# A change to a kernel

A Trainium2 kernel in raw Bass. Each change is traced through the code before it is run; then its result is given, and at the end why.

## The inputs

From the reference program:

~~~python
kernel_name = 'mk_xattn_ffn_d1_seqx_r4_0d354f'
~~~

The reference program's inputs, by name, type and shape:

~~~text
x: float32 [4, 512, 256]
ctx_1024: float32 [4, 512, 256]
mask_Bx1x1xS2_ff0: float32 [4, 1, 1, 512]
L0_xattn_W_Q: float32 [16, 256, 64]
L0_xattn_W_K: float32 [16, 256, 64]
L0_xattn_W_V: float32 [16, 256, 64]
L0_xattn_W_O: float32 [16, 64, 256]
L0_xattn_b_Q: float32 [16, 64]
L0_xattn_b_K: float32 [16, 64]
L0_xattn_b_V: float32 [16, 64]
L0_xattn_b_O: float32 [256]
L0_ffn_shared_w1: float32 [512, 256]
L0_ffn_shared_w2: float32 [256, 512]
L0_ffn_expert_w1: float32 [8, 512, 256]
L0_ffn_expert_w2: float32 [8, 256, 512]
L0_ffn_router_w: float32 [8, 256]
L0_ffn_ln_gamma: float32 [256]
L0_ffn_ln_beta: float32 [256]
~~~

## The kernel

This version passes the check below. Parts that the changes do not touch are left out, as marked.

~~~python
from contextlib import ExitStack
import concourse.bass as bass
from concourse import mybir
F32 = mybir.dt.float32
F32R = mybir.dt.float32r
U32 = mybir.dt.uint32
I32 = mybir.dt.int32
ALU = mybir.AluOpType
ACT = mybir.ActivationFunctionType
AX = mybir.AxisListType
P = 128
B, S, D = 4, 512, 256
T = B * S
NT = T // P
KT = D // P
H, DH = 16, 64
HP = H // 2
QT = S // P
F = 512
FT = F // P
NE = 8
EPS = 1e-5
# ... lines 23 to 28 left out
S_ALL = P * QT * (QT + 1) // 2
T_UNITS = [[0], [1, 3], [2]]
T_W = [S - P * j for j in range(QT)]
T_OFF = {0: 0, 1: T_W[0], 3: T_W[0] + T_W[1], 2: T_W[0] + T_W[1] + T_W[3]}
def wait_alone(eng, s, value, passed):
    eng.wait_ge(s, value)
    eng.sem_inc(passed, 1)
def attention(nc, ap, zt):
    with ExitStack() as ctx:
        def sb(name, shape, dt=F32):
            return ctx.enter_context(nc.sbuf_tensor(name, shape, dt))
# ... lines 40 to 44 left out
def attention_seen_keys(nc, x, ctx_t, mask, wkqv, bkq_d, ident_d, zt, xh, xl, lowest, future):
    ctx = ExitStack()
    with ctx:
        def sb(name, shape, dt=F32):
            return ctx.enter_context(nc.sbuf_tensor(name, shape, dt))
        def sem(name):
            return ctx.enter_context(nc.semaphore(name))
# ... lines 52 to 54 left out
        ident = sb("ident", [P, P])
# ... lines 56 to 60 left out
        stats = sb("stats", [P, 2, QT, 6])
        mv = sb("mv", [P, 2, QT, 2])
        var_eps = sb("var_eps", [P, 2, QT])
        neg_half = sb("neg_half", [P, QT])
        rstd = sb("rstd", [P, 2, QT])
# ... lines 66 to 72 left out
        NSB = 4
        sc = sb("sc", [P, NSB, S_ALL])
        mx = sb("mx", [P, NSB, QT])
# ... lines 76 to 83 left out
        pps = ctx.enter_context(nc.psum_tensor("pps", [P, 2, 512], F32))
        SB_ = [(0, 0), (0, P), (1, 0), (2, 0)]
# ... lines 86 to 89 left out
        s_zero, s_gp, s_tab, passed = sem("s_zero"), sem("s_gp"), sem("s_tab"), sem("passed")
# ... lines 91 to 98 left out
        C = {s_wkq: 16, s_wv: 16, s_skq: 3, s_sv: 2, s_proj: 3 * B, s_hi: 4 * B, s_lo: 4 * B,
# ... lines 100 to 102 left out
        def at(turn, s, k):
            return turn * C[s] + (C[s] + k)
# ... lines 105 to 108 left out
        def split(index, last=False):
# ... lines 110 to 112 left out
        def projected(index, last=False):
# ... lines 114 to 124 left out
        def schedule(eng, step):
            for k in range(-5, 0):
                step(0, k, False)
            with eng.Fori(0, HP - 1) as hp:
                for k in range(NH):
                    step(hp, k, False)
            for k in range(NH):
                step(HP - 1, k, True)
# ... lines 133 to 152 left out
            def turn(hp, last):
                if not last:
                    sp.wait_ge(s_skq, at(hp, s_skq, C[s_skq]))
                    sp.dma_start(wraw[:, 0:2], wkqv[hp + 1, :, 0:2]).then_inc(s_wkq, 16)
                    sp.wait_ge(s_sv, at(hp, s_sv, C[s_sv]))
                    sp.dma_start(wraw[:, 2], wkqv[hp + 1, :, 2]).then_inc(s_wv, 16)
                for u in range(B):
                    sp.wait_ge(s_za, at(hp, s_za, 2 * u + 2))
                    sp.dma_start(zt[hp, :, u * S:(u + 1) * S], zz[:, u % 2]).then_inc(s_zo[u % 2], 16)
# ... lines 162 to 167 left out
        def _(pool):
# ... lines 169 to 179 left out
            def power(b):
                pool.wait_ge(s_ve, b + 1)
                pool.tensor_tensor(rstd[:, b % 2], var_eps[:, b % 2], neg_half[:], ALU.pow).then_inc(s_rstd, 1)
# ... lines 183 to 216 left out
            def step(turn, k, last_turn):
                if head(k + 2, last_turn):
                    n = k + 2
                    wait_alone(pool, s_rc, at(turn, s_rc, n + 1), passed)
                    for i in range(QT):
                        e = sc[:, n % NSB, S_OFF[i]:S_OFF[i] + S_W[i]]
                        pool.tensor_tensor(e, e, rc[:, n % NSB, i:i + 1].to_broadcast([P, S_W[i]]), ALU.mult).then_inc(s_nrm, 1)
                if not last_turn:
                    if k == 1:
                        split_kq(turn, 1)
                    if k == 4:
                        split_v(turn, 1)
            schedule(pool, step)
        @block.tensor
        def _(pe):
# ... lines 232 to 243 left out
            def project(turn, which, u, last_turn, between=None):
# ... lines 245 to 270 left out
            def scores(turn, n):
# ... lines 272 to 274 left out
                for i in range(QT):
                    bank, col = SB_[i]
# ... lines 277 to 286 left out
            def turn_probs(turn, n, units):
                if 0 in units:
                    pe.wait_ge(s_nrm, at(turn, s_nrm, 4 * n + 4))
                for m in units:
                    tiles = T_UNITS[m]
# ... lines 292 to 311 left out
            def step(turn, k, last_turn):
# ... lines 313 to 330 left out
        def _(act):
# ... lines 332 to 347 left out
            def high(turn, which, u, last_turn):
                n = unit(which, u)
                act.wait_ge(s_proj, at(turn, s_proj, projected(n, last_turn)))
                src = pps[:, n % 2, :]
# ... lines 352 to 354 left out
                elif which == Q_:
                    for s in range(2):
                        rows = slice(s * DH, (s + 1) * DH)
# ... lines 358 to 376 left out
            def z_copy(turn, n):
                u, s = n // 2, n % 2
                rows = slice(s * DH, (s + 1) * DH)
# ... lines 380 to 383 left out
            def step(turn, k, last_turn):
                if k >= 0:
                    probs_high(turn, k)
                if head(k + 2, last_turn):
                    exps(turn, k + 2)
                for which, u in step_projections(k, last_turn):
                    high(turn, which, u, last_turn)
                if k >= 0:
                    z_copy(turn, k)
            schedule(act, step)
        @block.vector
        def _(dve):
# ... lines 396 to 435 left out
            def low(turn, which, u, last_turn):
                n = unit(which, u)
                src = pps[:, n % 2, :]
# ... lines 439 to 442 left out
                elif which == Q_:
                    for s in range(2):
                        rows = slice(s * DH, (s + 1) * DH)
# ... lines 446 to 459 left out
            def masked_max(turn, n):
# ... lines 461 to 463 left out
                for i in range(QT):
                    bank, col = SB_[i]
# ... lines 466 to 470 left out
            def negate_max(turn, n):
# ... lines 472 to 475 left out
                dve.tensor_tensor(lowest[:, u], lowest[:, u], mx[:, n % NSB, :], ALU.min).then_inc(s_low, 1)
            def reciprocal(turn, n):
                dve.wait_ge(s_exp, at(turn, s_exp, 4 * n + 4))
                dve.reciprocal(rc[:, n % NSB, :], rs[:, n % NSB, :]).then_inc(s_rc, 1)
            def probs_low(turn, n, m):
# ... lines 481 to 483 left out
                dve.tensor_tensor(pl[:, n % 2, o:o + w], tps[:, g % 2, 0:w], ph[:, n % 2, o:o + w].bitcast(F32),
                                  ALU.subtract).then_inc(s_pl, 1)
            def z_add(turn, n):
                u, s = n // 2, n % 2
                rows = slice(s * DH, (s + 1) * DH)
                dve.wait_ge(s_zc, at(turn, s_zc, n + 1))
                dve.tensor_tensor(zz[rows, u % 2, :], zps[DH:P, :], zz[rows, u % 2, :], ALU.add).then_inc(s_za, 1)
            def step(turn, k, last_turn):
# ... lines 492 to 512 left out
def attention_all_keys(nc, ap, zt, xh, xl, lowest, future):
    ctx = ExitStack()
    with ctx:
        def sb(name, shape, dt=F32):
            return ctx.enter_context(nc.sbuf_tensor(name, shape, dt))
        def sem(name):
            return ctx.enter_context(nc.semaphore(name))
        ident, ones = sb("ident_a", [P, P]), sb("ones_a", [P, P])
# ... lines 521 to 531 left out
        sc = sb("sc_a", [P, S])
        mx, nm, rs, rc = (sb(n, [P, 1]) for n in ("mx_a", "nm_a", "rs_a", "rc_a"))
        pt = sb("pt", [P, QT, P])
        zz = sb("zz_a", [P, S])
        pps = ctx.enter_context(nc.psum_tensor("pps_a", [P, 3, S], F32))
# ... lines 537 to 541 left out
        a_in, a_gp, a_near, a_count, a_again, passed = (sem(n) for n in (
            "a_in", "a_gp", "a_near", "a_count", "a_again", "a_passed"))
        a_ld, a_kqv, a_copy, a_vt, a_sc, a_vec, a_nm, a_exp, a_p, a_pt, a_ptc, a_z, a_out = (sem(n) for n in (
            "a_ld", "a_kqv", "a_copy", "a_vt", "a_sc", "a_vec", "a_nm", "a_exp", "a_p", "a_pt", "a_ptc", "a_z", "a_out"))
        UNITS = [(s, i) for s in range(2) for i in range(QT)]
        C = {a_ld: 48, a_kqv: 1, a_copy: 3, a_vt: 1, a_sc: 8, a_vec: 63, a_nm: 8, a_exp: 8, a_p: 8, a_pt: 8, a_ptc: 8,
             a_z: 8, a_out: 16}
        block = ctx.enter_context(nc.Block())
        def loops(eng, turn):
            eng.wait_ge(a_again, 1)
# ... lines 552 to 557 left out
        def _(sp):
            sp.dma_start(ident[:], ap["ident"]).then_inc(a_in, 16)
            sp.dma_start(bias[:], ap["bkq"]).then_inc(a_in, 16)
            def turn(hp, b, at):
                sp.wait_ge(a_out, at(a_out, 0))
                sp.dma_start(w[:], ap["wkqv"][hp]).then_inc(a_ld, 16)
                sp.dma_start(mask[:], ap["mask"][b]).then_inc(a_ld, 16)
                sp.dma_start(c[:], ap["ctx_t"].rearrange("p k (b n) -> b p k n", b=B)[b]).then_inc(a_ld, 16)
                sp.wait_ge(a_z, at(a_z, 8))
                sp.wait_ge(a_vec, at(a_vec, C[a_vec]))
                sp.dma_start(zt.rearrange("h p (b n) -> h b p n", b=B)[hp, b], zz[:]).then_inc(a_out, 16)
# ... lines 569 to 581 left out
        def _(pe):
# ... lines 583 to 585 left out
            def turn(hp, b, at):
# ... lines 587 to 598 left out
                for g, (s, i) in enumerate(UNITS):
                    rows = slice(s * DH, (s + 1) * DH)
                    pe.wait_ge(a_z, at(a_z, g))
                    pe.matmul(sps[:], kqv[rows, 1, i * P:(i + 1) * P], kqv[rows, 0, :], start=True, stop=True).then_inc(a_sc, 1)
# ... lines 603 to 612 left out
        def _(act):
            def turn(hp, b, at):
                for g in range(len(UNITS)):
                    act.wait_ge(a_nm, at(a_nm, g + 1))
                    act.activation(sc[:], sc[:], ACT.Exp, bias=nm[:], scale=SCALE, accum_out=rs[:]).then_inc(a_exp, 1)
            loops(act, turn)
        @block.vector
        def _(dve):
            dve.memset(ones[:], 1.0).then_inc(a_near, 1)
            dve.scalar_tensor_tensor(out=near[:], in0=lowest[:], scalar=-W8 * FAR_BELOW, in1=future[:],
                                     op0=ALU.add, op1=ALU.is_lt).then_inc(a_near, 1)
            dve.wait_ge(a_near, 2)
            dve.tensor_reduce(nears[:], near[:].rearrange("p b i -> p (b i)"), AX.X, ALU.add).then_inc(a_near, 1)
# ... lines 626 to 631 left out
            def turn(hp, b, at):
                done = [0]
                def link(ins):
                    done[0] += 1
                    ins.then_inc(a_vec, 1)
                    dve.wait_ge(a_vec, at(a_vec, done[0]))
# ... lines 638 to 642 left out
                for which in (0, 1):
                    dve.tensor_scalar(kqv[:, which, :], pps[:, which, :], bias[:, bass.ds(hp, 1), which], None, ALU.add).then_inc(a_copy, 1)
# ... lines 645 to 647 left out
                for g, (s, i) in enumerate(UNITS):
# ... lines 649 to 658 left out
                    dve.tensor_scalar(nm[:], mx[:], -SCALE, None, ALU.mult).then_inc(a_nm, 1)
                    dve.wait_ge(a_exp, at(a_exp, g + 1))
                    link(dve.reciprocal(rc[:], rs[:]))
                    dve.tensor_scalar(sc[:], sc[:], rc[:], None, ALU.mult).then_inc(a_p, 1)
                    dve.wait_ge(a_pt, at(a_pt, g + 1))
                    dve.tensor_copy(pt[:], tps[:]).then_inc(a_ptc, 1)
                    dve.wait_ge(a_z, at(a_z, g + 1))
                    link(dve.tensor_copy(zz[s * DH:(s + 1) * DH, diag], zps[s * DH:(s + 1) * DH, :]))
                assert done[0] == C[a_vec], done
# ... lines 668 to 673 stand in the diff
            return ctx.enter_context(nc.sbuf_tensor(name, shape, dt))
        keep = {
            "x2": sb("x2", [P, NT, D]),
            "h": sb("h", [P, NT, D]),
            "slot": sb("slot", [P, NT], U32),
            "prob": sb("prob", [P, NT]),
            "expert": sb("expert", [P, NA], I32),
            "ident": sb("ident2", [P, P]),
            "t1": sb("t1", [P, NE + 1, KT, F], F32R),
            "t2": sb("t2", [P, NE + 1, FT, D], F32R),
            "s1": sb("s1", [P, NE + 1, F]),
            "s2": sb("s2", [P, NE + 1, D]),
# ... lines 686 to 688 left out
def route(nc, ap, zt, rows_in, x2, h, slot, prob, expert, ident, t1, t2, s1, s2):
    ctx = ExitStack()
    with ctx:
        def sb(name, shape, dt=F32):
            return ctx.enter_context(nc.sbuf_tensor(name, shape, dt))
        def sem(name):
            return ctx.enter_context(nc.semaphore(name))
        wo = sb("wo", [P, HP, D])
# ... lines 697 to 709 stand in the diff
        rstd = sb("rstd2", [P, QT])
        neg_half = sb("neg_half2", [P, QT])
        numbers = sb("numbers", [P, NA])
        before = sb("before", [P, P])
# ... lines 714 to 719 left out
        ends = sb("ends", [P, 2, NE])
        first = sb("first", [P, NE])
        pos = sb("pos", [P, NT, NE])
        fslot = sb("fslot", [P, NT])
# ... lines 724 to 775 stand in the diff
                pool.sem_inc(s, c)
            pool.memset(zero[:], 0.0).then_inc(r_gp, 1)
            pool.memset(neg_half[:], -0.5).then_inc(r_gp, 1)
            pool.memset(ones[:], 1.0).then_inc(r_gp, 1)
            pool.iota(numbers[:], pattern=[[1, NA]], base=0, channel_multiplier=0,
                      allow_small_or_imprecise_dtypes=True).then_inc(r_gp, 1)
            pool.wait_ge(r_gp, 4)
            pool.affine_select(out=before[:], in_=ones[:], compare_op=ALU.is_gt, fill=0.0, base=0,
# ... lines 784 to 794 stand in the diff
                pool.tensor_tensor(hb, hb, rows[:, 1:2, :].to_broadcast([P, QT, D]), ALU.mult).then_inc(r_hg, 1)
                pool.wait_ge(r_hx, at(b, r_hx, 0))
# ... lines 797 to 837 stand in the diff
            pe.wait_ge(r_bv, 1)
# ... lines 839 to 850 stand in the diff
                pe.wait_ge(r_add, at(b, r_add, 4 * k + 4))
                pe.matmul(wps[:, 0, :], ones[:], wsum[:, k % 2, 0:F], start=True, stop=True)
                pe.matmul(wps[:, 1, 0:D], ones[:], wsum[:, k % 2, F:], start=True, stop=True).then_inc(r_sum, 1)
            def logits(b):
                pe.wait_ge(r_h, at(b, r_h, 1))
                pe.wait_ge(r_hc, at(b, r_hc, 0))
                for kt in range(KT):
                    for t in range(QT):
                        last = pe.transpose(hps[:, kt, t * P:(t + 1) * P], hx[:, t, kt * P:(kt + 1) * P], ident[:])
                last.then_inc(r_ht, 1)
                pe.wait_ge(r_hc, at(b, r_hc, 1))
                pe.wait_ge(r_e, at(b, r_e, 0))
                for t in range(QT):
# ... lines 864 to 877 stand in the diff
            pe.matmul(cps[:, 0], before[:], hot[:], start=True, stop=True)
# ... lines 879 to 959 stand in the diff
                    done[0] += 1
                    ins.then_inc(r_link, 1)
                    dve.wait_ge(r_link, at(b, r_link, done[0]))
                def wide(v):
                    return v.rearrange("p (t o) -> p t o", o=1).to_broadcast([P, QT, NE])
                m, e, below, cand = (small[:, n] for n in range(4))
# ... lines 966 to 973 stand in the diff
                link(dve.reciprocal(pr, es))
                link(dve.tensor_tensor(prob[:].rearrange("p (b t) -> p b t", b=B)[:, b], pr, em, ALU.mult))
                link(dve.tensor_tensor(below, e, wide(em), ALU.is_lt))
                link(dve.scalar_tensor_tensor(out=cand, in0=below, scalar=float(NE), in1=iota, op0=ALU.mult, op1=ALU.add))
# ... lines 978 to 990 stand in the diff
            def link(ins):
                done[0] += 1
                ins.then_inc(r_tail, 1)
                dve.wait_ge(r_tail, done[0])
            rank, total = cps[:, 0], cps[:, 1]
            link(dve.tensor_copy(count[:, 0], total))
            src, dst = 0, 1
            for k in (1, 2, 4, 8):
                link(dve.tensor_copy(count[:, dst, 0:k], count[:, src, 0:k]))
                link(dve.tensor_tensor(count[:, dst, k:], count[:, src, k:], count[:, src, 0:NT - k], ALU.add))
                src, dst = dst, src
# ... lines 1002 to 1013 left out
            link(dve.tensor_tensor(first[:], ends[:, a], first[:], ALU.subtract))
            link(dve.tensor_tensor(pos[:], count[:, src], total, ALU.subtract))
            link(dve.tensor_tensor(pos[:], pos[:], rank, ALU.add))
            link(dve.scalar_tensor_tensor(out=pos[:], in0=first[:].rearrange("p (o n) -> p o n", o=1).to_broadcast([P, NT, NE]),
# ... lines 1018 to 1030 stand in the diff
    with ctx:
        def sb(name, shape, dt=F32):
            return ctx.enter_context(nc.sbuf_tensor(name, shape, dt))
        def ps(name):
            return ctx.enter_context(nc.psum_tensor(name, [P, 2, 512], F32))
        def sem(name):
            return ctx.enter_context(nc.semaphore(name))
        hb = sb("hb", [P, 2, D])
        hh, hl = sb("hh", [P, 2, KT, P], F32R), sb("hl", [P, 2, KT, P], F32R)
        zf = sb("zf", [P, 2, F])
# ... lines 1041 to 1059 stand in the diff
            if not isinstance(j, int) or 2 * j + m >= 0:
                eng.wait_ge(s, j * 2 + (m + 1))
        def after_dma(eng, s, n):
            j, m = n
            if not isinstance(j, int) or 2 * j + m >= 0:
                eng.wait_ge(s[m % 2], j * 16 + 16 * (m // 2 + 1))
        def there(n):
            j, m = n
            return not isinstance(j, int) or 0 <= 2 * j + m < NA
        def number(n):
            return n[0] * 2 + n[1]
        def schedule(eng, step):
            def at(m):
                return lambda k: (0, m + k)
            for m in LEAD:
                step(at(m))
            with eng.Fori(0, BODY) as j:
                for m in (LEAD.stop, LEAD.stop + 1):
                    step(lambda k, m=m: (j, m + k))
            for m in (NA - 2, NA - 1, NA):
                step(at(m))
        block = ctx.enter_context(nc.Block())
        @block.sync
        def _(sp):
# ... lines 1084 to 1089 stand in the diff
                step(lambda k, m=m: (0, m + k))
# ... lines 1091 to 1121 stand in the diff
                return pe.value_load(expert[0:1, bass.ds(number(n), 1)], min_val=0, max_val=NE)
            def step(i):
                n = i(2)
                if there(n):
# ... lines 1126 to 1151 left out
                if there(n):
# ... lines 1153 to 1157 left out
                    for v, j in parts:
                        last = pe.matmul(yps[:, k, 0:D], v[:, k, j, :], t2[:, bass.ds(e, 1), j, :].rearrange("p o n -> p (o n)"),
                                         start=((v, j) == parts[0]), stop=((v, j) == parts[-1]))
                    last.then_inc(f_y, 1)
            schedule(pe, step)
# ... lines 1163 to 1168 stand in the diff
                    after(act, f_ht, n)
                    after(act, f_f, i(0))
                    act.activation(hh[:, k].rearrange("p t n -> p (t n)"), hps[:, k, 0:D], ACT.Copy).then_inc(f_hh, 1)
                n = i(0)
# ... lines 1173 to 1176 left out
                    act.activation(gh[:, k].rearrange("p t n -> p (t n)"), gps[:, k, :], ACT.Copy).then_inc(f_gh, 1)
                n = i(1)
                if there(n):
                    k = n[1] % 2
# ... lines 1181 to 1187 stand in the diff
                return dve.value_load(expert[0:1, bass.ds(number(n), 1)], min_val=0, max_val=NE)
            def step(i):
                n = i(2)
                if there(n):
                    k = n[1] % 2
                    after(dve, f_hh, n)
                    dve.tensor_tensor(hl[:, k].rearrange("p t n -> p (t n)"), hps[:, k, 0:D],
                                      hh[:, k].bitcast(F32).rearrange("p t n -> p (t n)"), ALU.subtract).then_inc(f_hl, 1)
                n = i(1)
                if there(n):
# ... lines 1198 to 1201 left out
                    dve.tensor_tensor(zf[:, k], fps[:, k, :], s1[:, bass.ds(e, 1), :].rearrange("p o n -> p (o n)"), ALU.mult).then_inc(f_z, 1)
                n = i(0)
                if there(n):
                    k = n[1] % 2
                    after(dve, f_gh, n)
                    dve.tensor_tensor(gl[:, k].rearrange("p t n -> p (t n)"), gps[:, k, :],
                                      gh[:, k].bitcast(F32).rearrange("p t n -> p (t n)"), ALU.subtract).then_inc(f_gl, 1)
                n = i(-1)
                if there(n):
                    k = n[1] % 2
                    e = block_expert(n)
                    after(dve, f_y, n)
# ... lines 1214 to 1225 stand in the diff
    import concourse.bacc as _bacc
    from concourse import mybir as _mybir
    from concourse.bass_utils import run_bass_kernel_spmd as _run
    a = {k: _np.asarray(v) for k, v in inputs.items()}
# ... lines 1230 to 1254 left out
    rows_in, rows_out = (nc.dram_tensor(n, (NA * P, D), _mybir.dt.float32, kind="Internal").ap() for n in ("rows_in", "rows_out"))
# ... lines 1256 to 1258 left out
~~~

## The check

Each version is built for the chip and then run in the instruction-level simulator with its race detector on. The run must end, and the outputs must be finite and agree with the reference within bounds. A version can fail by a data race, a semaphore race, a deadlock, NaN or inf, wrong values, a read of memory that it has not written, or a refusal by the build. The simulator fills memory that was never written with NaN and refuses most reads of bytes that still belong to an earlier tile.

## Change 1, to the kernel above

~~~diff
--- before.py
+++ after.py
@@ -668,6 +668,7 @@
             loops(dve, turn)
 NB = NT + NE - 1
 NA = NT + NB
+NS = NT // 2
 def feed_forward(nc, ap, zt, rows_in, rows_out, out):
     with ExitStack() as ctx:
         def sb(name, shape, dt=F32):
@@ -697,13 +698,14 @@
         rows = sb("rows", [P, 3, D])
         wr = sb("wr", [P, KT, NE])
         bv = sb("bv", [P, HP])
-        bvw = sb("bvw", [P, HP, P])
         zs = sb("zs", [P, 2, HP, P])
         hx = sb("hx", [P, QT, D])
         hs = sb("hs", [P, KT, S])
-        ww = sb("ww", [P, 2, KT * F + FT * D])
-        wa = sb("wa", [P, 2, KT * F + FT * D])
+        bvw = hs[:].rearrange("p k (g n) -> p (k g) n", n=P)
+        ww = sb("ww", [P, 3, KT * F + FT * D])
+        wa = sb("wa", [P, KT * F + FT * D])
         wsum = sb("wsum", [P, 2, F + D])
+        over = sb("over", [P, F + D])
         stats = sb("stats2", [P, QT, 6])
         mv = sb("mv2", [P, QT, 2])
         ve = sb("ve2", [P, QT])
@@ -724,52 +726,65 @@
         ended = sb("ended", [P, NB, NE])
         fexp = sb("fexp", [P, NB])
         zero = sb("zero", [P, D])
-        ops = ctx.enter_context(nc.psum_tensor("ops", [P, 2, 512], F32))
+        NO = 3
+        ops = ctx.enter_context(nc.psum_tensor("ops", [P, NO, 512], F32))
         hps = ctx.enter_context(nc.psum_tensor("hps", [P, 2, 512], F32))
         wps = ctx.enter_context(nc.psum_tensor("wps", [P, 2, 512], F32))
-        rps = ctx.enter_context(nc.psum_tensor("rps", [P, QT, NE], F32))
-        cps = ctx.enter_context(nc.psum_tensor("cps", [P, 2, NT, NE], F32))
+        last_ps = ctx.enter_context(nc.psum_tensor("last_ps", [P, 512], F32))
+        rps = last_ps[:, 0:QT * NE].rearrange("p (t e) -> p t e", t=QT)
+        cps = last_ps[:, 256:512].rearrange("p (a t e) -> p a t e", a=2, t=NT)
         r_in, r_gp, r_x, r_bv, r_bo, r_xb, passed, r_fill = (sem(n) for n in (
             "r_in", "r_gp", "r_x", "r_bv", "r_bo", "r_xb", "r_passed", "r_fill"))
         r_z = [sem("r_z0"), sem("r_z1")]
-        r_w = [sem(f"r_w{k}") for k in range(2)]
-        r_abs, r_sgn, r_add, r_sum, r_size, r_big, r_t = (sem(n) for n in (
-            "r_abs", "r_sgn", "r_add", "r_sum", "r_size", "r_big", "r_t"))
+        r_w = [sem(f"r_w{k}") for k in range(3)]
+        r_abs, r_add, r_sum, r_size, r_over, r_div, r_round, r_t = (sem(n) for n in (
+            "r_abs", "r_add", "r_sum", "r_size", "r_over", "r_div", "r_round", "r_t"))
         r_o, r_res, r_dve, r_link, r_ve, r_pow, r_n2, r_hg, r_h, r_ht, r_hc, r_log, r_e, r_ez = (sem(n) for n in (
             "r_o", "r_res", "r_dve", "r_link", "r_ve", "r_pow", "r_n2", "r_hg", "r_h", "r_ht", "r_hc", "r_log", "r_e", "r_ez"))
-        r_hot, r_cnt, r_tail, r_rows, r_sct, r_hx = sem("r_hot"), sem("r_cnt"), sem("r_tail"), sem("r_rows"), sem("r_sct"), sem("r_hx")
-        NNORM, NSOFT = 5 * QT, 8
-        C = {r_z[0]: 32, r_z[1]: 32, r_o: QT, r_res: QT, r_dve: NNORM, r_link: NSOFT, r_ve: 2, r_pow: 2, r_n2: 1, r_hg: 1,
+        r_hot, r_cnt, r_tail, r_rows, r_hx = sem("r_hot"), sem("r_cnt"), sem("r_tail"), sem("r_rows"), sem("r_hx")
+        NNORM, NSOFT = 2 * QT, 8
+        C = {r_z[0]: 32, r_z[1]: 32, r_o: QT, r_xb: 1, r_res: QT, r_dve: NNORM, r_link: NSOFT, r_ve: 1, r_pow: 1, r_n2: 1, r_hg: 1,
              r_h: 1, r_ht: 1, r_hc: 1, r_hx: 1, r_log: 1, r_e: 1, r_ez: 1,
-             r_w[0]: 32, r_w[1]: 16, r_abs: 3, r_sgn: 3, r_add: 12, r_sum: 3, r_size: 6, r_big: 6, r_t: 6}
+             r_w[0]: 16, r_w[1]: 16, r_w[2]: 16, r_abs: 3, r_add: 12, r_sum: 3, r_size: 6, r_over: 6, r_div: 6, r_round: 3, r_t: 3}
         WK = 3
         TURNS = (NE + 1) // WK
         assert TURNS * WK == NE + 1 and TURNS == B - 1
         W1 = KT * F
         def at(turn, s, k):
             return turn * C[s] + (C[s] + k)
-        def wait_reuse(eng, turn, k):
-            eng.wait_ge(r_t, at(turn, r_t, (0, -2, 2)[k]))
+        def bank(t):
+            return t % NO
+        def turns(eng, turn):
+            with eng.Fori(0, TURNS - 1) as b:
+                turn(b, True)
+            turn(TURNS - 1, False)
         block = ctx.enter_context(nc.Block())
         @block.sync
         def _(sp):
-            for d, s in ((ident, "ident"), (wo, "wo"), (rows, "rows"), (wr, "wr"), (bv, "bv")):
+            for d, s in ((wo, "wo"), (bv, "bv"), (rows, "rows"), (ident, "ident"), (wr, "wr")):
                 sp.dma_start(d[:], ap[s]).then_inc(r_in, 16)
             sp.dma_start(x2[:], ap["x"].rearrange("(t p) d -> p t d", p=P)).then_inc(r_x, 16)
-            def heads_out(b):
+            def heads_out(b, tiles=range(QT)):
                 zv = zt.rearrange("h p (b t q) -> b t p h q", b=B, q=P)
-                for t in range(QT):
+                for t in tiles:
                     sp.wait_ge(r_o, at(b, r_o, t - 1))
                     sp.dma_start(zs[:, t % 2], zv[b, t]).then_inc(r_z[t % 2], 16)
-            heads_out(0)
+            def weights(b):
+                for k in range(WK):
+                    sp.wait_ge(r_t, at(b, r_t, k - 2))
+                    sp.dma_start(ww[:, k], ap["w"][b * WK + k]).then_inc(r_w[k], 16)
+            def turn(b, more):
+                heads_out(b + 1)
+                if more:
+                    weights(b + 1)
+            heads_out(0, (0, 1))
+            weights(0)
+            heads_out(0, (2, 3))
             sp.wait_ge(r_gp, 1)
-            sp.dma_start(rows_in[T:].rearrange("(n p) d -> p n d", p=P),
+            sp.dma_start(rows_in[NS * P:(NS + NB) * P].rearrange("(n p) d -> p n d", p=P),
                          zero[:].rearrange("p (o d) -> p o d", o=1).to_broadcast([P, NB, D])).then_inc(r_fill, 16)
-            with sp.Fori(0, B - 1) as b:
-                for k in range(WK):
-                    wait_reuse(sp, b, k)
-                    sp.dma_start(ww[:, k % 2], ap["w"][b * WK + k]).then_inc(r_w[k % 2], 16)
-                heads_out(b + 1)
+            turns(sp, turn)
+            sp.wait_ge(r_fill, 16)
         @block.gpsimd
         def _(pool):
             for s, c in C.items():
@@ -784,11 +799,12 @@
                                pattern=[[1, P]], channel_multiplier=-1).then_inc(r_gp, 1)
             pool.wait_ge(r_x, 16)
             pool.wait_ge(r_bv, 2)
-            pool.tensor_tensor(x2[:], x2[:], rows[:, 0:1, :].to_broadcast([P, NT, D]), ALU.add).then_inc(r_xb, 1)
-            def powers(b):
-                for k in range(2):
-                    pool.wait_ge(r_ve, at(b, r_ve, k + 1))
-                    pool.tensor_tensor(rstd[:], ve[:], neg_half[:], ALU.pow).then_inc(r_pow, 1)
+            def add_bias(b):
+                xb = x2[:].rearrange("p (b t) d -> p b t d", b=B)[:, b]
+                pool.tensor_tensor(xb, xb, rows[:, 0:1, :].to_broadcast([P, QT, D]), ALU.add).then_inc(r_xb, 1)
+            def power(b):
+                pool.wait_ge(r_ve, at(b, r_ve, 1))
+                pool.tensor_tensor(rstd[:], ve[:], neg_half[:], ALU.pow).then_inc(r_pow, 1)
             def scale_shift(b):
                 hb = h[:].rearrange("p (b t) d -> p b t d", b=B)[:, b]
                 wait_alone(pool, r_n2, at(b, r_n2, 1), passed)
@@ -797,41 +813,31 @@
                 wait_alone(pool, r_hg, at(b, r_hg, 1), passed)
                 pool.tensor_tensor(hx[:], hb, rows[:, 2:3, :].to_broadcast([P, QT, D]), ALU.add).then_inc(r_h, 1)
             def size_sums(b, k):
-                a1 = wa[:, k % 2, 0:W1].rearrange("p (t n) -> p t n", t=KT)
-                a2 = wa[:, k % 2, W1:].rearrange("p (t n) -> p t n", t=FT)
-                pool.wait_ge(r_sum, at(b, r_sum, k - 1 if k != 1 else -1))
+                a1 = wa[:, 0:W1].rearrange("p (t n) -> p t n", t=KT)
+                a2 = wa[:, W1:].rearrange("p (t n) -> p t n", t=FT)
+                pool.wait_ge(r_sum, at(b, r_sum, (0, -1, 1)[k]))
                 wait_alone(pool, r_abs, at(b, r_abs, k + 1), passed)
                 pool.tensor_tensor(wsum[:, k % 2, 0:F], a1[:, 0], a1[:, 1], ALU.add).then_inc(r_add, 1)
                 pool.tensor_tensor(wsum[:, k % 2, F:], a2[:, 0], a2[:, 1], ALU.add).then_inc(r_add, 1)
                 for j in range(2, FT):
                     wait_alone(pool, r_add, at(b, r_add, 4 * k + j), passed)
                     pool.tensor_tensor(wsum[:, k % 2, F:], wsum[:, k % 2, F:], a2[:, j], ALU.add).then_inc(r_add, 1)
-            def ternary(b, k):
-                pool.wait_ge(r_sgn, at(b, r_sgn, k + 1))
-                wait_alone(pool, r_big, at(b, r_big, 2 * k + 2), passed)
-                e = b * WK + k
-                pool.tensor_tensor(t1[:, bass.ds(e, 1)].rearrange("p o t n -> p (o t n)"), wa[:, k % 2, 0:W1], ww[:, k % 2, 0:W1],
-                                   ALU.mult).then_inc(r_t, 1)
-                pool.tensor_tensor(t2[:, bass.ds(e, 1)].rearrange("p o t n -> p (o t n)"), wa[:, k % 2, W1:], ww[:, k % 2, W1:],
-                                   ALU.mult).then_inc(r_t, 1)
-            powers(0)
+            def turn(b, more):
+                add_bias(b + 1)
+                if more:
+                    for k in range(WK - 1):
+                        size_sums(b + 1, k)
+                power(b + 1)
+                scale_shift(b + 1)
+                if more:
+                    size_sums(b + 1, WK - 1)
+            add_bias(0)
+            for k in range(WK - 1):
+                size_sums(0, k)
+            power(0)
             scale_shift(0)
-            with pool.Fori(0, B - 1) as b:
-                size_sums(b, 0)
-                size_sums(b, 1)
-                ternary(b, 0)
-                size_sums(b, 2)
-                ternary(b, 1)
-                powers(b + 1)
-                ternary(b, 2)
-                scale_shift(b + 1)
-            pool.wait_ge(r_fill, 16)
-            pool.wait_ge(r_rows, 16 * B)
-            pool.wait_ge(r_hx, at(B - 1, r_hx, 1))
-            pool.wait_ge(r_tail, TAIL)
-            for t in range(NT):
-                pool.indirect_dma_start(rows_in, bass.IndirectOffsetOnAxis(ap=slot[:, t:t + 1], axis=0), h[:, t, :], None).then_inc(r_sct, 16)
-            pool.wait_ge(r_sct, 16 * NT)
+            size_sums(0, WK - 1)
+            turns(pool, turn)
         @block.tensor
         def _(pe):
             pe.wait_ge(r_in, 80)
@@ -839,12 +845,12 @@
             for g in range(HP):
                 last = pe.matmul(wps[:, 1, 0:D], bvw[:, g, :], wo[:, g, :], start=(g == 0), stop=(g == HP - 1))
             last.then_inc(r_bo, 1)
-            def project(b):
-                for t in range(QT):
+            def project(b, tiles=range(QT)):
+                for t in tiles:
                     pe.wait_ge(r_z[t % 2], at(b, r_z[t % 2], 16 * (t // 2 + 1)))
-                    pe.wait_ge(r_res, at(b, r_res, t - 1))
+                    pe.wait_ge(r_res, at(b, r_res, max(t - NO + 1, 0)))
                     for g in range(HP):
-                        last = pe.matmul(ops[:, t % 2, 0:D], zs[:, t % 2, g, :], wo[:, g, :], start=(g == 0), stop=(g == HP - 1))
+                        last = pe.matmul(ops[:, bank(t), 0:D], zs[:, t % 2, g, :], wo[:, g, :], start=(g == 0), stop=(g == HP - 1))
                     last.then_inc(r_o, 1)
             def sizes(b, k):
                 pe.wait_ge(r_size, at(b, r_size, 2 * k))
@@ -864,14 +870,17 @@
                     for kt in range(KT):
                         last = pe.matmul(rps[:, t, :], hs[:, kt, t * P:(t + 1) * P], wr[:, kt, :], start=(kt == 0), stop=(kt == 1))
                 last.then_inc(r_log, 1)
+            def turn(b, more):
+                sizes(b, 0)
+                project(b + 1, (0,))
+                sizes(b, 1)
+                project(b + 1, (1, 2))
+                sizes(b, 2)
+                project(b + 1, (3,))
+                logits(b)
             pe.wait_ge(r_gp, 3)
             project(0)
-            with pe.Fori(0, B - 1) as b:
-                sizes(b, 0)
-                sizes(b, 1)
-                project(b + 1)
-                sizes(b, 2)
-                logits(b)
+            turns(pe, turn)
             logits(B - 1)
             pe.wait_ge(r_hot, B)
             pe.wait_ge(r_gp, 5)
@@ -879,81 +888,74 @@
             pe.matmul(cps[:, 1], ones[:], hot[:], start=True, stop=True).then_inc(r_cnt, 1)
         @block.scalar
         def _(act):
-            def weights(b, k):
-                act.wait_ge(r_w[k % 2], at(b, r_w[k % 2], 16 * (k // 2 + 1)))
-                act.activation(wa[:, k % 2], ww[:, k % 2], ACT.Abs).then_inc(r_abs, 1)
-                act.wait_ge(r_abs, at(b, r_abs, k + 1))
-                act.activation(ww[:, k % 2], ww[:, k % 2], ACT.Sign).then_inc(r_sgn, 1)
-            def router(b):
+            def sizes(b, k):
+                act.wait_ge(r_w[k], at(b, r_w[k], 16))
+                act.wait_ge(r_add, at(b, r_add, 4 * k))
+                act.activation(wa[:], ww[:, k], ACT.Abs).then_inc(r_abs, 1)
+            def router(b, loop_half=False):
                 act.wait_ge(r_ht, at(b, r_ht, 1))
                 act.wait_ge(r_log, at(b, r_log, 0))
                 act.activation(hs[:], hps[:], ACT.Copy).then_inc(r_hc, 1)
                 act.activation(h[:].rearrange("p (b t) d -> p b t d", b=B)[:, b], hx[:], ACT.Copy).then_inc(r_hx, 1)
                 wait_alone(act, r_hx, at(b, r_hx, 1), passed)
-                act.dma_start(rows_in[0:T].rearrange("(b t p) d -> b p t d", b=B, p=P)[b],
+                at_row = b * S if loop_half else (NB * P + b * S)
+                act.dma_start(rows_in[bass.ds(at_row, S)].rearrange("(t p) d -> p t d", p=P),
                               h[:].rearrange("p (b t) d -> p b t d", b=B)[:, b]).then_inc(r_rows, 16)
                 act.wait_ge(r_e, at(b, r_e, 1))
                 act.activation(small[:, 1], small[:, 0], ACT.Exp).then_inc(r_ez, 1)
-            with act.Fori(0, B - 1) as b:
-                for k in range(WK):
-                    weights(b, k)
-                router(b)
+            def turn(b, more):
+                if more:
+                    for k in range(WK):
+                        sizes(b + 1, k)
+                router(b, more)
+            for k in range(WK):
+                sizes(0, k)
+            turns(act, turn)
             router(B - 1)
+            act.wait_ge(r_rows, 16 * B)
         @block.vector
         def _(dve):
             dve.wait_ge(r_in, 80)
-            dve.tensor_copy(bvw[:], bv[:].rearrange("p (h o) -> p h o", o=1).to_broadcast([P, HP, P])).then_inc(r_bv, 1)
+            dve.tensor_copy(bvw, bv[:].rearrange("p (h o) -> p h o", o=1).to_broadcast([P, HP, P])).then_inc(r_bv, 1)
             dve.wait_ge(r_bo, 1)
             dve.tensor_tensor(rows[:, 0, :], rows[:, 0, :], wps[:, 1, 0:D], ALU.add).then_inc(r_bv, 1)
-            dve.wait_ge(r_xb, 1)
+            def tile(v, b, t):
+                return v[:, bass.ds(b * QT + t, 1), :].rearrange("p o d -> p (o d)")
+            def residual(b, t):
+                dve.wait_ge(r_xb, at(b, r_xb, 1))
+                dve.wait_ge(r_o, at(b, r_o, t + 1))
+                dve.tensor_tensor(tile(x2, b, t), ops[:, bank(t), 0:D], tile(x2, b, t), ALU.add).then_inc(r_res, 1)
             def norms(b):
-                done = [0]
-                def link(ins):
-                    done[0] += 1
-                    ins.then_inc(r_dve, 1)
-                    dve.wait_ge(r_dve, at(b, r_dve, done[0]))
-                def tile(v, t):
-                    return v[:, bass.ds(b * QT + t, 1), :].rearrange("p o d -> p (o d)")
-                def norm(src, k):
-                    for t in range(QT):
-                        dve.bn_stats(stats[:, t, :], tile(src, t)).then_inc(r_dve, 1)
-                    done[0] += QT
-                    wait_alone(dve, r_dve, at(b, r_dve, done[0]), passed)
-                    for t in range(QT):
-                        dve.bn_aggr(mv[:, t, :], stats[:, t, :]).then_inc(r_dve, 1)
-                    done[0] += QT
-                    wait_alone(dve, r_dve, at(b, r_dve, done[0]), passed)
-                    dve.tensor_scalar(ve[:], mv[:, :, 1], EPS, None, ALU.add).then_inc(r_ve, 1)
-                    dve.wait_ge(r_pow, at(b, r_pow, k + 1))
-                    for t in range(QT):
-                        last = dve.tensor_scalar(tile(h, t), tile(src, t), mv[:, t, 0:1], rstd[:, t:t + 1], ALU.subtract, ALU.mult)
-                        if k == 0:
-                            last.then_inc(r_dve, 1)
-                    if k == 0:
-                        done[0] += QT
-                        wait_alone(dve, r_dve, at(b, r_dve, done[0]), passed)
-                    else:
-                        last.then_inc(r_n2, 1)
+                wait_alone(dve, r_res, at(b, r_res, QT), passed)
                 for t in range(QT):
-                    dve.wait_ge(r_o, at(b, r_o, t + 1))
-                    dve.tensor_tensor(tile(x2, t), ops[:, t % 2, 0:D], tile(x2, t), ALU.add).then_inc(r_res, 1)
-                wait_alone(dve, r_res, at(b, r_res, QT), passed)
-                norm(x2, 0)
-                norm(h, 1)
-                assert done[0] == C[r_dve], done
+                    dve.bn_stats(stats[:, t, :], tile(x2, b, t)).then_inc(r_dve, 1)
+                wait_alone(dve, r_dve, at(b, r_dve, QT), passed)
+                for t in range(QT):
+                    dve.bn_aggr(mv[:, t, :], stats[:, t, :]).then_inc(r_dve, 1)
+                dve.wait_ge(r_dve, at(b, r_dve, 2 * QT))
+                dve.tensor_scalar(ve[:], mv[:, :, 1], 1.0 + EPS, EPS * EPS, ALU.mult, ALU.add).then_inc(r_ve, 1)
+                dve.wait_ge(r_pow, at(b, r_pow, 1))
+                for t in range(QT):
+                    last = dve.tensor_scalar(tile(h, b, t), tile(x2, b, t), mv[:, t, 0:1], rstd[:, t:t + 1], ALU.subtract, ALU.mult)
+                last.then_inc(r_n2, 1)
             def weights(b, k):
                 e = bass.ds(b * WK + k, 1)
                 sc1, sc2 = s1[:, e, :].rearrange("p o n -> p (o n)"), s2[:, e, :].rearrange("p o n -> p (o n)")
                 dve.wait_ge(r_sum, at(b, r_sum, k + 1))
                 dve.tensor_scalar(sc1, wps[:, 0, :], 1.0 / D, 1e-5, ALU.mult, ALU.max).then_inc(r_size, 1)
                 dve.tensor_scalar(sc2, wps[:, 1, 0:D], 1.0 / F, 1e-5, ALU.mult, ALU.max).then_inc(r_size, 1)
-                dve.wait_ge(r_size, at(b, r_size, 2 * k + 2))
-                a1 = wa[:, k % 2, 0:W1].rearrange("p (t n) -> p t n", t=KT)
-                a2 = wa[:, k % 2, W1:].rearrange("p (t n) -> p t n", t=FT)
-                dve.scalar_tensor_tensor(out=a1, in0=a1, scalar=2.0, in1=s1[:, e, :].to_broadcast([P, KT, F]),
-                                         op0=ALU.mult, op1=ALU.is_gt).then_inc(r_big, 1)
-                dve.scalar_tensor_tensor(out=a2, in0=a2, scalar=2.0, in1=s2[:, e, :].to_broadcast([P, FT, D]),
-                                         op0=ALU.mult, op1=ALU.is_gt).then_inc(r_big, 1)
+                wait_alone(dve, r_size, at(b, r_size, 2 * k + 2), passed)
+                dve.reciprocal(over[:, 0:F], sc1).then_inc(r_over, 1)
+                dve.reciprocal(over[:, F:], sc2).then_inc(r_over, 1)
+                dve.wait_ge(r_over, at(b, r_over, 2 * k + 2))
+                for first, size, tiles, sc in ((0, W1, KT, over[:, 0:F]), (W1, FT * D, FT, over[:, F:])):
+                    wv = ww[:, k, first:first + size].rearrange("p (t n) -> p t n", t=tiles)
+                    dve.tensor_tensor(wv, wv, sc.rearrange("p (o n) -> p o n", o=1).to_broadcast([P, tiles, size // tiles]), ALU.mult).then_inc(r_div, 1)
+                dve.wait_ge(r_div, at(b, r_div, 2 * k + 2))
+                dve.tensor_scalar(ww[:, k], ww[:, k], ROUND, ROUND, ALU.add, ALU.subtract).then_inc(r_round, 1)
+                dve.wait_ge(r_round, at(b, r_round, k + 1))
+                dve.tensor_scalar(t1[:, e].rearrange("p o t n -> p (o t n)"), ww[:, k, 0:W1], 1.0, -1.0, ALU.min, ALU.max)
+                dve.tensor_scalar(t2[:, e].rearrange("p o t n -> p (o t n)"), ww[:, k, W1:], 1.0, -1.0, ALU.min, ALU.max).then_inc(r_t, 1)
             def softmax(b):
                 done = [0]
                 def link(ins):
@@ -966,8 +968,8 @@
                 mx, em, es, ix, pr = (tiny[:, n] for n in range(5))
                 iota = numbers[:, 0:NE].rearrange("p (o n) -> p o n", o=1).to_broadcast([P, QT, NE])
                 dve.wait_ge(r_log, at(b, r_log, 1))
-                link(dve.tensor_reduce(mx, rps[:], AX.X, ALU.max))
-                dve.tensor_tensor(m, rps[:], wide(mx), ALU.subtract).then_inc(r_e, 1)
+                link(dve.tensor_reduce(mx, rps, AX.X, ALU.max))
+                dve.tensor_tensor(m, rps, wide(mx), ALU.subtract).then_inc(r_e, 1)
                 dve.wait_ge(r_ez, at(b, r_ez, 1))
                 link(dve.tensor_reduce(em, e, AX.X, ALU.max))
                 link(dve.tensor_reduce(es, e, AX.X, ALU.add))
@@ -978,13 +980,20 @@
                 link(dve.tensor_reduce(ix, cand, AX.X, ALU.min))
                 dve.tensor_tensor(hot[:].rearrange("p (b t) e -> p b t e", b=B)[:, b], iota, wide(ix), ALU.is_equal).then_inc(r_hot, 1)
                 assert done[0] == C[r_link], done
+            def turn(b, more):
+                weights(b, 0)
+                residual(b + 1, 0)
+                weights(b, 1)
+                residual(b + 1, 1)
+                residual(b + 1, 2)
+                weights(b, 2)
+                residual(b + 1, 3)
+                norms(b + 1)
+                softmax(b)
+            for t in range(QT):
+                residual(0, t)
             norms(0)
-            with dve.Fori(0, B - 1) as b:
-                weights(b, 0)
-                weights(b, 1)
-                norms(b + 1)
-                weights(b, 2)
-                softmax(b)
+            turns(dve, turn)
             softmax(B - 1)
             dve.wait_ge(r_cnt, 1)
             done = [0]
@@ -1018,13 +1027,14 @@
                                           scalar=float(P), in1=pos[:], op0=ALU.mult, op1=ALU.add))
             link(dve.tensor_tensor(pos[:], pos[:], hot[:], ALU.mult))
             link(dve.tensor_reduce(fslot[:], pos[:], AX.X, ALU.add))
-            link(dve.tensor_scalar(slot[:], fslot[:], float(T), None, ALU.add))
+            link(dve.tensor_scalar(slot[:], fslot[:], float(NS * P), None, ALU.add))
             link(dve.tensor_tensor(ended[:], numbers[:, 0:NB].rearrange("p (n o) -> p n o", o=1).to_broadcast([P, NB, NE]),
                                    end.to_broadcast([P, NB, NE]), ALU.is_ge))
             link(dve.tensor_reduce(fexp[:], ended[:], AX.X, ALU.add))
-            link(dve.tensor_scalar(expert[:, NT:NA], fexp[:], 1.0, float(NE), ALU.add, ALU.min))
-            link(dve.tensor_scalar(expert[:, 0:NT], numbers[:, 0:NT], 0.0, None, ALU.mult))
+            link(dve.tensor_scalar(expert[:], numbers[:], 0.0, None, ALU.mult))
+            link(dve.tensor_scalar(expert[:, NS:NS + NB], fexp[:], 1.0, float(NE), ALU.add, ALU.min))
             assert done[0] == TAIL, done[0]
+ROUND = 1.5 * 2.0 ** 23
 TAIL = 29
 def run_experts(nc, rows_in, rows_out, out, x2, h, slot, prob, expert, ident, t1, t2, s1, s2):
     ctx = ExitStack()
@@ -1041,19 +1051,18 @@
         gf = sb("gf", [P, 2, F])
         gh, gl = sb("gh", [P, 2, FT, P], F32R), sb("gl", [P, 2, FT, P], F32R)
         yb = sb("yb", [P, 2, D])
-        GB = 4
-        ysh = sb("ysh", [P, GB, D])
-        yrt = sb("yrt", [P, GB, D])
+        ysh = sb("ysh", [P, NT, D])
+        yrt = sb("yrt", [P, NT, D])
         hps, fps, gps, yps = ps("hps3"), ps("fps"), ps("gps"), ps("yps")
         f_ld = [sem("f_ld0"), sem("f_ld1")]
         f_st = [sem("f_st0"), sem("f_st1")]
         f_ht, f_hh, f_hl, f_f, f_z, f_silu, f_gt, f_gh, f_gl, f_y, f_yb, passed = (sem(n) for n in (
             "f_ht", "f_hh", "f_hl", "f_f", "f_z", "f_silu", "f_gt", "f_gh", "f_gl", "f_y", "f_yb", "f_passed"))
-        f_sh = [sem(f"f_sh{k}") for k in range(GB)]
-        f_rt = [sem(f"f_rt{k}") for k in range(GB)]
+        f_sh = [sem(f"f_sh{k}") for k in range(3)]
+        f_rt, f_sct = sem("f_rt"), sem("f_sct")
         f_mid, f_sum, f_out = sem("f_mid"), sem("f_sum"), sem("f_out")
-        LEAD = range(-4, 3)
-        BODY = (NA - 5) // 2
+        LEAD = range(-4, NS - 3)
+        BODY = (NA - 2 - LEAD.stop) // 2
         assert LEAD.stop + 2 * BODY == NA - 2
         def after(eng, s, n):
             j, m = n
@@ -1084,6 +1093,8 @@
             def step(i):
                 n = i(4)
                 if there(n):
+                    if isinstance(n[0], int) and n[1] == NS:
+                        sp.wait_ge(f_sct, 16 * NT)
                     after(sp, f_ht, i(2))
                     sp.dma_start(hb[:, n[1] % 2], rows_in.rearrange("(n p) d -> n p d", p=P)[number(n)]).then_inc(f_ld[n[1] % 2], 16)
             for m in LEAD:
@@ -1091,31 +1102,28 @@
             with sp.Fori(0, BODY - 1) as j:
                 for m in (LEAD.stop, LEAD.stop + 1):
                     step(lambda k, m=m: (j, m + k))
-            sh = rows_out.rearrange("(t p) d -> t p d", p=P)
-            for s in range(2):
-                sp.wait_ge(f_st[s], 16 * ((NA + 1 - s) // 2))
-            for t in range(NT):
-                if t >= GB:
-                    sp.wait_ge(f_mid, t - GB + 1)
-                sp.dma_start(ysh[:, t % GB], sh[t]).then_inc(f_sh[t % GB], 16)
+            sh = rows_out.rearrange("(t p) d -> p t d", p=P)
+            for n in (NS - 2, NS - 1):
+                sp.wait_ge(f_st[n % 2], 16 * (n // 2 + 1))
+            sp.dma_start(ysh[:, 0:NS], sh[:, 0:NS]).then_inc(f_sh[0], 16)
+            for t in range(NS, NT):
+                n = NB + t
+                sp.wait_ge(f_st[n % 2], 16 * (n // 2 + 1))
+                sp.dma_start(ysh[:, t], sh[:, n]).then_inc(f_sh[1 + t % 2], 16)
             for t in range(NT):
                 sp.wait_ge(f_sum, t + 1)
                 sp.dma_start(out.rearrange("(t p) d -> t p d", p=P)[t], x2[:, t, :]).then_inc(f_out, 16)
             sp.wait_ge(f_out, 16 * NT)
         @block.gpsimd
         def _(pool):
-            def step(i):
-                n = i(-1)
-                if there(n):
-                    after(pool, f_yb, n)
-                    pool.dma_start(rows_out.rearrange("(n p) d -> n p d", p=P)[number(n)], yb[:, n[1] % 2]).then_inc(f_st[n[1] % 2], 16)
-            schedule(pool, step)
-            for s in range(2):
-                pool.wait_ge(f_st[s], 16 * ((NA + 1 - s) // 2))
             for t in range(NT):
-                if t >= GB:
-                    pool.wait_ge(f_sum, t - GB + 1)
-                pool.indirect_dma_start(yrt[:, t % GB, :], None, rows_out, bass.IndirectOffsetOnAxis(ap=slot[:, t:t + 1], axis=0)).then_inc(f_rt[t % GB], 16)
+                pool.indirect_dma_start(rows_in, bass.IndirectOffsetOnAxis(ap=slot[:, t:t + 1], axis=0), h[:, t, :], None).then_inc(f_sct, 16)
+            for n in (NS + NB - 2, NS + NB - 1):
+                pool.wait_ge(f_st[n % 2], 16 * (n // 2 + 1))
+            for t in range(NT):
+                pool.indirect_dma_start(yrt[:, t, :], None, rows_out[0:(NS + NB) * P], bass.IndirectOffsetOnAxis(ap=slot[:, t:t + 1], axis=0)).then_inc(f_rt, 16)
+            pool.wait_ge(f_sh[0], 16)
+            pool.tensor_tensor(x2[:, 0:NS], x2[:, 0:NS], ysh[:, 0:NS], ALU.add).then_inc(f_mid, 1)
         @block.tensor
         def _(pe):
             def block_expert(n):
@@ -1163,6 +1171,9 @@
         @block.scalar
         def _(act):
             def step(i):
+                n = i(-2)
+                if there(n):
+                    store(n)
                 n = i(2)
                 if there(n):
                     k = n[1] % 2
@@ -1181,7 +1192,11 @@
                     after(act, f_z, n)
                     after(act, f_gt, i(-1))
                     act.activation(gf[:, k], zf[:, k], ACT.Silu).then_inc(f_silu, 1)
+            def store(n):
+                after(act, f_yb, n)
+                act.dma_start(rows_out.rearrange("(n p) d -> n p d", p=P)[number(n)], yb[:, n[1] % 2]).then_inc(f_st[n[1] % 2], 16)
             schedule(act, step)
+            store((0, NA - 1))
         @block.vector
         def _(dve):
             def block_expert(n):
@@ -1214,12 +1229,15 @@
                     after_dma(dve, f_st, i(-3))
                     dve.tensor_tensor(yb[:, k], yps[:, k, 0:D], s2[:, bass.ds(e, 1), :].rearrange("p o n -> p (o n)"), ALU.mult).then_inc(f_yb, 1)
             schedule(dve, step)
+            dve.wait_ge(f_rt, 16 * NT)
             for t in range(NT):
-                dve.wait_ge(f_sh[t % GB], 16 * (t // GB + 1))
-                dve.tensor_tensor(x2[:, t, :], x2[:, t, :], ysh[:, t % GB], ALU.add).then_inc(f_mid, 1)
-                dve.wait_ge(f_mid, t + 1)
-                dve.wait_ge(f_rt[t % GB], 16 * (t // GB + 1))
-                dve.scalar_tensor_tensor(out=x2[:, t, :], in0=yrt[:, t % GB], scalar=prob[:, t:t + 1], in1=x2[:, t, :],
+                if t < NS:
+                    dve.wait_ge(f_mid, 1)
+                else:
+                    dve.wait_ge(f_sh[1 + t % 2], 16 * ((t - NS) // 2 + 1))
+                    dve.tensor_tensor(x2[:, t, :], x2[:, t, :], ysh[:, t], ALU.add).then_inc(f_mid, 1)
+                    dve.wait_ge(f_mid, t - NS + 2)
+                dve.scalar_tensor_tensor(out=x2[:, t, :], in0=yrt[:, t], scalar=prob[:, t:t + 1], in1=x2[:, t, :],
                                          op0=ALU.mult, op1=ALU.add).then_inc(f_sum, 1)
 def kernel(**inputs):
     import numpy as _np
~~~

### Trace

1. Hunks in order.
   - Constants: `NS = 8`, with NT=16, NB=23, NA=39.
   - Route buffers: `bvw` becomes a view of `hs`; `ww` has 3 slots, `wa` one; `over` is new.
   - PSUM: `ops` has 3 banks; `rps` and `cps` share `last_ps`.
   - Semaphores: new counts in `C`; `r_sgn`, `r_big`, `r_sct` go; `r_over`, `r_div`, `r_round` come.
   - SP, Pool, PE, ACT and DVE schedules in `route` are rotated around `turns`; the two norms become one; the ternary step moves to DVE.
   - `rows_in` layout: 8 shared blocks, 23 routed, 8 shared; `slot` and `expert` follow.
   - Experts: `ysh`/`yrt` hold 16 tiles; `f_sh` has 3 semaphores, `f_rt` and `f_sct` one each; scatter moves to Pool here; stores move to ACT; the tail is rewritten.

2. Space. Route per partition: `ww` +8192, `wa` -8192, `bvw` -4096, `over` +3072, so 1024 bytes less. PSUM: 3+2+2+1 = 8 banks. Experts: `ysh` and `yrt` grow by 12 KiB each. Persistent buffers are about 132 KiB and the printed expert buffers 56 KiB, about 188 KiB against about 208 usable. Fits.

3. `bvw` on `hs`: `[P,2,512]` viewed as `[P,8,128]` equals HP×P. Does ACT's `hs` write meet PE's read? `router(0)` waits `r_ht`, raised by a PE transpose after the `bvw` matmuls; the Trainium skill states that matmuls complete in program order. Closed. `wps[:, 1]` is read by DVE before `r_bv` reaches 2. Pool waits for that before `size_sums`, and `sizes(0,0)` needs their `r_add`. Closed.

4. Projection banks. `bank(t)=t%3`, wait `r_res` at `max(t-2,0)`. Tiles 0, 1, 2 wait for the whole previous batch. Tile 3 returns to bank 0 and waits for residual 0. `zs[t%2]` waits `r_o` at t-1, so tile t-2 is done. `residual` waits `r_xb` at(b,1), which is b+2, reached by the initial 1 plus b+1 `add_bias` calls.

5. Weight slots. `weights(b)` waits `r_t` at 3b+k+1, which is 3 initial plus 3(b-1)+k+1 completions: exactly the former user of slot k. `sizes(b,k)` waits 4k adds before overwriting the single `wa`. `wsum` buffers: k=0 waits all previous sums, k=1 waits -1, k=2 waits sum 0. DVE changes `ww` only after `r_sum`, which follows Abs. Counts are 6 over, 6 div, 3 round, 3 t per turn, equal to `C`.

6. Can the rotated turns block? At b=0, SP's `heads_out(1)` needs PE projections, then `weights(1)` needs DVE `weights(0,k)`. DVE `weights(0,2)` needs `residual(1,2)`, PE project(1,2) and `sizes(0,2)`; these need Pool `size_sums(0,2)`, ahead of its turn. ACT `sizes(1,2)` needs Pool `size_sums(1,1)`, ahead of `power(1)`. ACT then reaches `router(0)`, and Pool `scale_shift(1)` gets its `r_hx`. DVE `norms(1)` precedes `softmax(0)`, and `power(1)` does not need softmax. No cycle. At b=2, `more=False` drops exactly the fourth weight group; nine experts stand done.

7. Arithmetic. Two norms compose to 1/sqrt(v(1+ε)+ε²), whose v(1+ε)+ε² is the new `ve`. The size test 2|w|>s becomes round(w/s) clamped to ±1; a tie rounds to 0 in both. The instruction operands stay in SBUF for Pool. `r_dve` uses 4+4 = `NNORM` = 8.

8. `last_ps`: `rps` is columns 0–31, `cps` 256–511. The `cps` matmuls wait `r_hot` ≥ 4, after the last read of `rps` on DVE. `start=True` there clears bits, not data. Closed.

9. Layout. Loop batches 0 and 1 write rows 0–1023. Batches 2 and 3 use `NB*P + b*S`: 3968 and 4480, ending at 4992 = 39·128. Zero fill covers 1024–3967 and `slot` starts at 1024. `expert` is zeroed first and then filled at 8–30; 29 links remain.

10. Expert schedule. LEAD is -4..4, BODY=(39-2-5)/2=16, and 5+32=37. SP loads with m=4 reach n=8 as an integer, so `sp.wait_ge(f_sct, 16 * NT)` is met before block 8. The SP loop ends at 2·14+6+4=38. Could the scatters meet SP's loads of blocks 0–7? Actual targets begin at row 1024, so the bytes are disjoint. How the detector bounds an indirect destination is not printed.

11. Stores. ACT stores n at step n+2. DVE's `yb` for n was made at step n+1 and needs only ACT work of step n+1. Static steps give n≤2, the loop 3–34, the ends 35–37, and the last call 38. DVE's `after_dma(dve, f_st, i(-3))` makes store n-2 finish before store n on the same semaphore is issued, so partial waits on `f_st` are exact. The gathers wait for stores 29 and 30 and read blocks 0–30 only.

12. Tail waits. `f_rt` and `f_sct` are waited only at their full 256, so mixing does no harm. `f_sh[0]` has one DMA. For t≥8: `sp.dma_start(ysh[:, t], sh[:, n]).then_inc(f_sh[1 + t % 2], 16)`. So `f_sh[1]` takes t=8, 10, 12, 14, while DVE waits 16, 32, 48, 64 in turn.
    Is the load of t=8 finished before t=10 is issued? SP waits between them only on `f_st[0]` for n=32 and `f_st[1]` for n=33. Those stores depend on DVE, PE and ACT work on later blocks, none of which reads `ysh`. DVE waits on `f_sh` only after its schedule. The removed `f_mid` wait in the SP loop formerly gave this order.

13. Consequence. The Trainium skill's DMA page warns that when two DMAs in flight share a semaphore, one DMA's engine increments can fill the other's count, and asks for one semaphore per in-flight slot. Here DVE's `wait_ge(f_sh[1], 16)` can be met by part of t=8 plus part of t=10; likewise `f_sh[2]` with t=9 and 11. The two stores between them usually leave time for the earlier load, so values are likely right, but no edge states it.

14. `f_mid`: Pool raises 1 and DVE waits for it at t=0, then waits t-8+2 after each own increment. `x2` halves are disjoint until that wait. Output waits `f_sum` t+1. Closed.

15. Ranking. The unordered sharing of `f_sh[1]` and `f_sh[2]` is the one fault that follows from the printed lines. It is a semaphore race if the detector judges by ordering; if it judges by the run's actual overlap, it may stay silent. The scatter beside the block loads is the other riskiest access, and its bytes are disjoint. The forecast is a semaphore race, with considerable weight left on a pass.

Verdict before the run: it fails with a semaphore race (chance of passing: 47 in 100).

### Result

The version failed with a semaphore race.

~~~text
SemaphoreRace: DVE (I-6132) waits for semaphore $223 f_sh1 >= 16, which can be met by SP (I-4682) (incremented it to 16) and also by SP (I-4690) (incremented it to 48): on hardware the wait may pass after either.
~~~

## Trying a fix

Steps 12 and 13 found it: DVE's wait for `f_sh1` >= 16 counts the load of t=8 (I-4682), but nothing orders the later same-semaphore SP load (I-4690) after that. SP must see the previous load complete before reusing `f_sh[1]` or `f_sh[2]`.

~~~diff
--- before.py
+++ after.py
@@ -1110,4 +1110,6 @@
                 n = NB + t
                 sp.wait_ge(f_st[n % 2], 16 * (n // 2 + 1))
+                if t >= NS + 2:
+                    sp.wait_ge(f_sh[1 + t % 2], 16 * ((t - NS) // 2))
                 sp.dma_start(ysh[:, t], sh[:, n]).then_inc(f_sh[1 + t % 2], 16)
             for t in range(NT):
~~~

Before t=10, 12 and 14 SP waits for 16, 32 and 48 on `f_sh[1]`; the odd tiles do the same on `f_sh[2]`. Each later increment then follows the ones DVE counts. The waits need only loads already issued, so no cycle appears, and no semaphore or buffer is added. The `f_ld` and `f_st` chains already order reuse. What remains is a second fault hidden by the first, such as one in the final adds or values. Chance of passing: 88 in 100.

The patched version passed the check.

The run confirms that the ordered loads satisfy the check; the patched version was not run on a chip. The patch cures the fault on both semaphores, `f_sh[1]` and `f_sh[2]`. It keeps the 16-tile `ysh` and the three semaphores, but gives up the overlap of loads that share a semaphore: each waits until the previous one on its semaphore has landed. Loads of opposite parity may still overlap.

## Why change 1 failed

The rule comes from the Trainium skill's DMA page: engines add to a semaphore independently, so two loads in flight on one semaphore can jointly fill a count before the first has landed. An increment outside the count is safe when it is ordered after the wait or after the increments counted.

Before the change, `sp.wait_ge(f_mid, t - GB + 1)` held the next load on a slot until DVE had consumed the previous one. The change removed it.

A chip could be harmed too: DVE could add a partly stale `ysh` tile, though how often was not measured.

The trace in hindsight. Step 12 decided it, finding only `f_st` waits between the loads on `f_sh[1]`. Step 13 joined this to the DMA page's warning; its example used t=8 and t=10, while the increment to 48 belongs to the third load, t=12, by the same mechanism. The result settles step 15's doubt: the checker objects to what can meet the wait. Step 13 also named `f_sh[2]`, which the message does not; the patched version orders it as well. Step 10 left open how the detector bounds an indirect destination; the patched version keeps that scatter and passes, so the checker accepts it here.

To carry over. When a change widens a DMA buffer and drops the wait that paced slot reuse, check whether loads that still share a semaphore can now be in flight together while a wait counts only some of them. If so, give each its own semaphore, wait only for the full count of all of them, or order the next load after the earlier one has landed or after the wait that counts it.
